# A 256-step GRU, then a feed-forward block with eight routed experts

A Trainium2 kernel in raw Bass, and a series of changes to it. Each change is traced through the code, then its result is given.

The kernel computes the GRU's input gates for eight blocks of 256 columns; block 0 goes to an on-chip buffer, and the later blocks are stored to `gi_d` and loaded back. Each of the 256 steps runs `recur` on the tensor engine, then a vector `step` and a scalar `step` that turn `psG` into the new hidden state, held as fp16 halves in `hst` and in fp32 in `Hs`. The scalar engine's `keep` copies the state into `hb`, and the gate and up matmuls of `ORDER` read it from there, with router weights passing through `psM`. The large weights and `x` are loaded raw and split into fp16 high and low halves, high on the scalar engine and low on the vector engine. All SBUF data lives in one byte arena, and counting semaphores are all that orders the engines and DMAs.

## The inputs

The reference program's inputs, by name, type and shape:

~~~text
x: float32 [8, 256, 512]
cond_2048: float32 [8, 512]
L0_cond_W_ih: float32 [512, 1536]
L0_cond_W_hh: float32 [512, 1536]
L0_cond_b_ih: float32 [1536]
L0_cond_b_hh: float32 [1536]
L0_ffn_w_gate: float32 [512, 8]
L0_ffn_w_gate_up: float32 [8, 512, 512]
L0_ffn_w_down: float32 [8, 256, 512]
L0_ffn_w_sh_gate_up: float32 [512, 2048]
L0_ffn_w_sh_down: float32 [1024, 512]
~~~

## The kernel

This version passes the check below. Parts that the changes do not touch are left out, as marked.

~~~python
from contextlib import ExitStack
import numpy as np
import concourse.bass as bass
from concourse import mybir
ALU = mybir.AluOpType
ACT = mybir.ActivationFunctionType
AX = mybir.AxisListType
F32 = mybir.dt.float32
F16 = mybir.dt.float16
U32 = mybir.dt.uint32
U8 = mybir.dt.uint8
P = 128
B, T, D = 8, 256, 512
KC = 4
E = 8
TB = 32
NBLK = T // TB
N = TB * B
SUB = 16
CH = 2048
SHIFT = 2
A_SH = 2.0 ** -64
A_RT = 2.0 ** -74
CB = 1024.0
ARENA = 212832
PROD = ((0, 0), (0, 1), (1, 0))
GI_QUOTA = 34
FFN_QUOTA = 28
EARLY = 9
NEV = 4
UNITS = [(n, n + 16 if n < 8 else n - 8) for n in range(24)]
def ffn_order():
    out, mm = [], 0
    for n, i in UNITS:
        if n == 1:
            mm += 24
            out.append(("logits", n, mm))
        if n == 7:
            mm += 2
            out.append(("ct", n, mm))
        mm += 24
        out.append(("gu", n, mm))
        if n >= 8 and n % 2 == 0:
            mm += 1
            out.append(("cb", n, mm))
        if n >= 2:
            mm += 12
            out.append(("down", n - 2, mm))
    for n in (22, 23):
        mm += 12
        out.append(("down", n, mm))
    return out, mm
ORDER, BLOCK_MM = ffn_order()
LAG = 8
def adaln_ffn(nc, x, h0, wih, whh, bih, bhh, wr, wgu, wd, ident, iota, y):
    with ExitStack() as ctx:
        arena = ctx.enter_context(nc.sbuf_tensor("arena", [P, ARENA], U8))
        gi_d = nc.dram_tensor("gi_scratch", [NBLK, P, 12, N], F32)
        def psum(name):
            return ctx.enter_context(nc.psum_tensor(name, [P, 512], F32))
        def sem(name):
            return ctx.enter_context(nc.semaphore(name))
        def sems(name, n):
            return [sem(f"{name}{k}") for k in range(n)]
        def view(off, n, dt):
            size = 2 if dt == F16 else 4
            return arena[:, off:off + n * size].bitcast(dt)
        def need(e, s, v):
            if v > 0:
                e.wait_ge(s, v)
# ... lines 71 to 74 left out
        W_HH, W_GU, W_D, W_IH = 0, 12, 60, 72
        X_MAX = W_GU + SHIFT + 16
        D_MAX = W_GU + SHIFT + 32
        U0 = 87 * CH
        def raw(slot, n):
            return view(slot * CH, n * 512, F32)
        def half(slot, part):
            return view(slot * CH + part * 1024, 512, F16)
        gi_2 = view(U0 + 8192, 3072, F32).rearrange("p (s f n) -> p s f n", s=2, f=12)
        hb = [view(U0 + 4096 * k, 2048, F16).rearrange("p (s c n) -> p s c n", s=2, c=KC) for k in range(2)]
        gi = [view(U0 + 8192 + 6144 * k, 1536, F32).rearrange("p (f n) -> p f n", f=12) for k in range(2)]
        xy = view(U0 + 20480, 1024, F32).rearrange("p (c n) -> p c n", c=KC)
        xp_raw = U0 + 20480
        XS = [U0 + 4096, U0 + 24576]
        ev = [view(o, 256, F32) for o in (71 * CH, 71 * CH + 1024, 86 * CH, 86 * CH + 1024)]
        X = [view(o, 256, F32) for o in (U0 + 24576, U0 + 25600, 86 * CH)]
        AH = [view(o, 512, F16).rearrange("p (s n) -> p s n", s=2) for o in (U0 + 26624, U0 + 27648, 86 * CH + 1024)]
        g0 = U0 + 28672
        Tt = view(g0, 576, F32).rearrange("p (f m) -> p f m", f=12)
        g0 += 2304
        Hs, zh, qq, zc, nc1 = [view(g0 + 128 * k, 32, F32) for k in range(5)]
        h0f = qq
        g0 += 640
        Uv = view(g0, 96, F32)
        g0 += 384
        c0 = g0
        idf = view(c0, 128, F32)
        cT = view(c0, 256, F16)
        idh = view(c0 + 512, 128, F16)
        sc = view(c0 + 768, 32, F32)
        iot = view(c0 + 896, 8, F32)
        bi = view(c0 + 928, 12, F32)
        bh = view(c0 + 976, 12, F32)
        bs = view(c0 + 1024, 12, F32)
        wr_h = view(c0 + 1072, 64, F16).rearrange("p (s n) -> p s n", s=2)
        hst = [view(c0 + 1200 + 256 * k, 128, F16).rearrange("p (c q n) -> p c q n", q=4, c=KC) for k in range(2)]
        mx = view(c0 + 1712, 48, F32)
        gcol = view(c0 + 1904, 16, F32)
        rt = view(c0 + 1968, 128, F32)
        wr_raw = rt[:, 0:32]
        cmb = view(c0 + 2480, 32, F16).rearrange("p (t s e) -> p t s e", t=2, s=2)
        idx = view(c0 + 2544, 16, U32)
        sel = view(c0 + 2608, 8, F16)
        assert c0 + 2624 <= ARENA
        def x_raw(k):
            return view(xp_raw + CH * k, 512, F32)
        def x_half(p, k, part):
            return view(XS[p % 2] + CH * k + 1024 * part, 512, F16)
        def of_block(a, b):
            return a[:, 1024 * b:1024 * (b + 1)].rearrange("p (c n) -> p c n", c=KC)
        def c3(a):
            return a.rearrange("p (c b) -> p c b", b=B)
        def col(k):
            return sc[:, k:k + 1]
        Tin = Tt.rearrange("p f (i m) -> p f m i", i=3)
        U3 = c3(Uv)
        Ur, Uz, Un = Uv[:, 0:32], Uv[:, 32:64], Uv[:, 64:96]
        whv = [[view((W_HH + c * 3) * CH, 3 * 1024, F16)
                .rearrange("p (g s c k) -> p g s c k", g=3, s=2, c=KC)[:, :, part] for part in range(2)]
               for c in range(KC)]
        (PX0, PIH, PHH, PR, PH, PX1, PX, PGU, PD) = range(9)
        SX0, SIH, SHH, SR, SH_, SX1, SX, SGU, SD = range(10, 19)
        (C_SH, C_TR, C_TN, C_GI0, C_GI1, C_GI, C_IR, C_MIR, C_TG, C_OUT, C_T0, C_T1) = range(20, 32)
        ld_id, ld_small = sem("ld_id"), sem("ld_small")
        ld_ih, ld_hh, ld_xrest, ld_dmax = sems("ld_ih", 2), sems("ld_hh", 2), sems("ld_xrest", 2), sems("ld_dmax", 2)
        ld_xp = sem("ld_xp")
        ld_gu, ld_early, ld_late = sems("ld_gu", 6), sems("ld_early", 2), sems("ld_late", 3)
        ld_gi, ld_xy, st_y = sems("ld_gi", 2), sem("ld_xy"), sem("st_y")
        st_gi = sems("st_gi", NEV)
        ih_sum, hh_sum, x_sum, d_sum, gu_max = sem("ih_sum"), sem("hh_sum"), sem("x_sum"), sem("d_sum"), sem("gu_max")
        spread_cols, spread_in, spread_max, spread_out, scaled = (
            sem("spread_cols"), sem("spread_in"), sem("spread_max"), sem("spread_out"), sem("scaled"))
        v_chain = sem("v_chain")
        ih_hi, ih_lo, hh_hi, hh_lo, x_hi, x_lo = (sem(s) for s in ("ih_hi", "ih_lo", "hh_hi", "hh_lo", "x_hi", "x_lo"))
        gu_hi, gu_lo, d_hi, d_lo = (sem(s) for s in ("gu_hi", "gu_lo", "d_hi", "d_lo"))
        gi_mm, gi_ev_a, gi_ev_v, bias_ready, h_start, router_w = (
            sem(s) for s in ("gi_mm", "gi_ev_a", "gi_ev_v", "bias_ready", "h_start", "router_w"))
        step_mm, tr_r, tr_zn, red_r, red_zn, g_q, g_w, g_zc, g_zh, g_m, g_H, g_hi, g_lo = (
            sem(s) for s in ("step_mm", "tr_r", "tr_zn", "red_r", "red_zn", "g_q", "g_w", "g_zc", "g_zh", "g_m",
                             "g_H", "g_hi", "g_lo"))
        th_r, th_z, th_n, placed, kept = (sem(s) for s in ("th_r", "th_z", "th_n", "placed", "kept"))
        logit_mm, ct_mm, cb_mm, gate_up, down_mm = (sem(s) for s in ("logit_mm", "ct_mm", "cb_mm", "gate_up", "down_mm"))
        f_gate, f_hi, ct_kept, r_exp = (sem(s) for s in ("f_gate", "f_hi", "ct_kept", "r_exp"))
        f_up1, f_up2, f_cb, f_lo, f_out, combine = (sem(s) for s in ("f_up1", "f_up2", "f_cb", "f_lo", "f_out", "combine"))
        r_chain = sem("r_chain")
        def gi_piece_of(s):
            return (s * SUB * B) // N
        def gi_step(n):
            return (12 * (n - 12) + 12 + LAG) // GI_QUOTA
        def ffn_events(t):
            lo, hi = FFN_QUOTA * (t - TB), FFN_QUOTA * (t - TB + 1)
            if t >= T:
                lo, hi = FFN_QUOTA * (T - TB), 10 ** 6
            return [(b, kind, n) for b in range(NBLK) for kind, n, mm in ORDER if lo <= BLOCK_MM * b + mm + LAG < hi]
        X_STEP = {p: max(0, (144 * (p - 1)) // GI_QUOTA - 3) for p in range(2, NBLK)}
        ROUTER_STAGES = 3
        block = ctx.enter_context(nc.Block())
        @block.sync
        def _(e):
            def load(out, in_, s):
                e.dma_start(out, in_).then_inc(s, 16)
            def piece(w, dst, first, n, s):
                load(raw(dst, n), w[:, 512 * first:512 * (first + n)], s)
            def load_x(p):
                need(e, x_lo, 2 * p)
                load(view(xp_raw, 1024, F32), x[:, 1024 * p:1024 * (p + 1)], ld_xp)
            load(idf, ident, ld_id)
            load_x(0)
            for q in range(2):
                piece(wih, W_IH + SHIFT + 6 * q, 6 * q, 6, ld_ih[q])
            for q in range(2):
                piece(whh, W_HH + SHIFT + 6 * q, 6 * q, 6, ld_hh[q])
            for out, src in ((h0f, h0), (wr_raw, wr), (iot, iota), (bi, bih), (bh, bhh)):
                load(out, src, ld_small)
            load_x(1)
            for q in range(2):
                piece(x, X_MAX + 6 * q, 4 + 6 * q, 6, ld_xrest[q])
            for q in range(2):
                piece(wd, D_MAX + 8 * q, EARLY + 8 * q, (8, 7)[q], ld_dmax[q])
            for q in range(2):
                piece(wgu, W_GU + SHIFT + 8 * q, 8 * q, 8, ld_gu[q])
            e.wait_ge(hh_sum, 1)
            for q in range(2):
                piece(wd, W_D + SHIFT + 5 * q, 5 * q, (5, 4)[q], ld_early[q])
            e.wait_ge(x_sum, 6)
            for q in range(2, 4):
                piece(wgu, W_GU + SHIFT + 8 * q, 8 * q, 8, ld_gu[q])
            load_x(2)
            def load_gi(s):
                off, p = (s * SUB * B) % N, gi_piece_of(s)
                for k in range(NEV):
                    e.wait_ge(st_gi[k], 16 * 3 * p)
                e.wait_ge(g_w, SUB * (s - 1))
                load(gi[s % 2], gi_d[p, :, :, off:off + SUB * B], ld_gi[s % 2])
            for n in range(12, 12 * NBLK):
                if n % 12 == 0 and 2 < n // 12 + 1 < NBLK:
                    load_x(n // 12 + 1)
                e.wait_ge(gi_ev_a, n - 5)
                e.dma_start(gi_d[n // 12, :, n % 12, :], ev[n % NEV]).then_inc(st_gi[n % NEV], 16)
                if n == 38:
                    e.wait_ge(d_sum, 8)
                    for q in range(4, 6):
                        piece(wgu, W_GU + SHIFT + 8 * q, 8 * q, 8, ld_gu[q])
                if n == 72:
                    load_gi(2)
# ... lines 220 to 246 left out
        def _(e):
            def spread_cross(r, k0, nk):
                e.wait_ge(spread_cols, r)
                need(e, ld_id, 16)
                e.matmul(psM[0:nk, 0:128], gcol[:, k0:k0 + nk], idf[:, :], start=True, stop=True).then_inc(spread_in, 1)
            def spread_back(r, nk):
                e.wait_ge(spread_max, r)
                e.matmul(psM[:, 0:nk], mx[0:nk, 40:41].broadcast_to([nk, 128]), idf[0:nk, 0:nk],
                         start=True, stop=True).then_inc(spread_out, 1)
# ... lines 256 to 275 left out
            def all_gates():
                for n in range(12, 12 * NBLK):
                    yield from gates_of(n)
# ... lines 279 to 293 left out
            def combine_t(b):
                e.wait_ge(combine, b + 1)
                for tc in range(2):
                    r = e.matmul(psM[0:16, 128 * tc:128 * tc + 128], cmb[:, tc].rearrange("p s e -> p (s e)"), idh,
                                 start=True, stop=True)
                    if tc == 1:
                        r.then_inc(ct_mm, 1)
                    yield
            def combine_b(b, ex):
                e.wait_ge(ct_kept, b + 1)
                need(e, f_cb, 16 * b + 2 * ex)
                e.matmul(psM[:, 0:N], sel[0:16, ex:ex + 1].broadcast_to([16, 128]), cT[0:16, 0:N],
                         start=True, stop=True).then_inc(cb_mm, 1)
                yield
            def gate_and_up(b, n, i):
                u = 24 * b + n
                hh = hb[b % 2]
                if i < 16:
                    cols = ((4 + i // 2, (i % 2) * 128), (4 + i // 2, 256 + (i % 2) * 128))
# ... lines 313 to 315 left out
                e.wait_ge(kept, TB * (b + 1))
                need(e, f_up2, u - 1)
                if b == 0 and n < 2:
                    e.wait_ge(gi_ev_a, 12 * NBLK - 6)
                for gu, (ex, o) in enumerate(cols):
                    if b == 0:
                        e.wait_ge(gu_lo, 4 * ex + 4)
                    for c in range(KC):
                        for j, (ph, pw) in enumerate(PROD):
                            r = e.matmul(psU[u % 2][:, 256 * gu:256 * gu + N], half(W_GU + ex * 4 + c, pw)[:, o:o + 128],
                                         hh[:, ph, c, 0:N], start=(c == 0 and j == 0), stop=(c == KC - 1 and j == 2))
                            if gu == 1 and c == KC - 1 and j == 2:
                                r.then_inc(gate_up, 1)
                            yield
            def down(b, n, i):
                u, d = 24 * b + n, (i - 16) % 24
                e.wait_ge(f_lo, u + 1)
                if b == 0:
                    e.wait_ge(d_lo, d + 1)
                for hc in range(4):
                    if n == 0:
                        need(e, f_out, 4 * (b - 1) + hc + 1)
                    for j, (pa, pw) in enumerate(PROD):
                        r = e.matmul(psD[hc][:, 0:N], half(W_D + d, pw)[:, hc * 128:hc * 128 + 128], AH[u % 3][:, pa, 0:N],
                                     start=(n == 0 and j == 0), stop=(n == 23 and j == 2))
                        if hc == 3 and j == 2:
                            r.then_inc(down_mm, 1)
                        yield
            def all_ffn():
                for b in range(NBLK):
                    for kind, n, _ in ORDER:
                        i = UNITS[n][1]
                        if kind == "logits":
                            yield from logits(b)
                        elif kind == "gu":
                            yield from gate_and_up(b, n, i)
                        elif kind == "ct":
                            yield from combine_t(b)
                        elif kind == "cb":
                            yield from combine_b(b, i // 2)
                        else:
                            yield from down(b, n, i)
            def recur(t):
                prev = hst[(t + 1) % 2]
                if t == 0:
                    e.wait_ge(hh_lo, 12)
                    e.wait_ge(h_start, 1)
                else:
                    e.wait_ge(g_lo, t)
                for c in range(KC):
                    for part in range(2):
                        for j in range(4):
                            r = e.matmul(psG[32 * j:32 * j + 32, 0:384], prev[:, c].rearrange("p q n -> p (q n)"),
                                         whv[c][part][:, :, :, 32 * j:32 * j + 32], start=(c == 0 and part == 0),
                                         stop=(c == KC - 1 and part == 1), tile_position=(0, 32 * j))
                r.then_inc(step_mm, 1)
            spread_cross(1, PX0, 2)
            spread_back(1, 2)
            for n in range(4):
                for _ in gates_of(n):
                    pass
            spread_cross(2, PHH, 4)
            spread_back(2, 4)
            for n in range(4, 12):
# ... lines 380 to 401 left out
        def _(e):
            chain = [0]
            def link(ins):
                ins.then_inc(v_chain, 1)
                chain[0] += 1
            def linked():
                need(e, v_chain, chain[0])
            def rowmax(out, in_):
                return e.tensor_reduce(out, in_, AX.X, ALU.max, apply_absolute_value=True)
            def floors(k0, nk):
                bits = sc[:, k0:k0 + nk].bitcast(U32)
                linked()
                link(e.tensor_scalar(bits, bits, 0x7F800000, None, ALU.bitwise_and))
                linked()
                link(e.reciprocal(sc[:, 10 + k0:10 + k0 + nk], sc[:, k0:k0 + nk]))
                linked()
                return e.tensor_scalar(sc[:, 10 + k0:10 + k0 + nk], sc[:, 10 + k0:10 + k0 + nk], 2.0 ** 14, None, ALU.mult)
            def spread_rows(r, nk):
                e.wait_ge(spread_in, r)
                e.tensor_reduce(mx[0:nk, 40:41], psM[0:nk, 0:128], AX.X, ALU.max).then_inc(spread_max, 1)
            def spread_scale(r, k0, nk):
                e.wait_ge(spread_out, r)
                link(e.tensor_scalar(sc[:, k0:k0 + nk], psM[:, 0:nk], 2.0 ** -40, None, ALU.max))
            def prod(out, a, b, k):
                linked()
                link(e.scalar_tensor_tensor(out=col(out), in0=col(a), scalar=k, in1=col(b), op0=ALU.mult, op1=ALU.mult))
            def low(src, hi, lo, scale, done_hi, v, done):
                e.wait_ge(done_hi, v)
                e.scalar_tensor_tensor(out=lo, in0=src, scalar=scale, in1=hi, op0=ALU.mult,
                                       op1=ALU.subtract).then_inc(done, 1)
            def low_ih(k):
                low(raw(W_IH + SHIFT + k, 1), half(W_IH + k, 0), half(W_IH + k, 1), col(SIH), ih_hi, k + 1, ih_lo)
            def low_hh(k):
                low(raw(W_HH + SHIFT + k, 1), half(W_HH + k, 0), half(W_HH + k, 1), col(SHH), hh_hi, k + 1, hh_lo)
            def low_x(p, k):
                low(x_raw(k), x_half(p, k, 0), x_half(p, k, 1), col((SX0, SX1, SX)[min(p, 2)]), x_hi, 2 * p + k + 1, x_lo)
            def gates_out(n):
                e.wait_ge(gi_mm, n + 1)
                e.wait_ge(bias_ready, 1)
                e.tensor_scalar(gi_2[:, :, n], gi_ps[n % 6][:, 0:N].rearrange("p (s n) -> p s n", s=2), col(C_GI0),
                                bs[:, n:n + 1], ALU.mult, ALU.add).then_inc(gi_ev_v, 1)
            for k in range(2):
                link(e.memset(hst[k], 0.0))
# ... lines 445 to 450 left out
            linked()
            e.wait_ge(ih_sum, 1)
            rowmax(gcol[:, PIH:PIH + 1], mx[:, 41:44]).then_inc(spread_cols, 1)
            spread_rows(1, 2)
            spread_scale(1, PX0, 2)
# ... lines 456 to 467 left out
            linked()
            e.wait_ge(hh_sum, 1)
            link(rowmax(gcol[:, PHH:PHH + 1], mx[:, 44:46]))
            linked()
            e.wait_ge(ld_xp, 32)
            rowmax(gcol[:, PX1:PX1 + 1], view(xp_raw, 1024, F32)).then_inc(spread_cols, 1)
            spread_rows(2, 4)
            spread_scale(2, PHH, 4)
            linked()
            link(e.tensor_scalar(col(PH), col(PH), 1.0, None, ALU.max))
            floors(PHH, 4).then_inc(scaled, 1)
            e.wait_ge(scaled, 2)
            prod(C_SH, SHH, SH_, 1.0)
            prod(C_TN, PHH, PH, 2.0 ** -28)
            link(e.tensor_tensor(bs[:, 0:8], bi[:, 0:8], bh[:, 0:8], ALU.add))
            link(e.tensor_copy(bs[:, 8:12], bi[:, 8:12]))
            linked()
            link(e.tensor_scalar(bs, bs, col(C_SH), None, ALU.mult))
            linked()
            e.scalar_tensor_tensor(out=col(C_GI0), in0=col(C_T0), scalar=1.0, in1=col(C_SH),
                                   op0=ALU.mult, op1=ALU.mult).then_inc(bias_ready, 1)
            link(e.tensor_scalar(hst[1][:, :, 0], c3(h0f), col(SH_), None, ALU.mult))
            link(e.tensor_scalar(Hs, h0f, col(SH_), None, ALU.mult))
            link(e.memset(nc1, -0.5))
            linked()
            e.tensor_tensor(hst[1][:, :, 2], c3(Hs), hst[1][:, :, 0], ALU.subtract).then_inc(h_start, 1)
            link(e.tensor_scalar(bh, bh, col(C_SH), None, ALU.mult))
            link(e.tensor_scalar(nc1, nc1, col(SH_), None, ALU.mult))
            link(e.tensor_scalar(col(C_TR), col(C_TN), 0.5, None, ALU.mult))
            linked()
            e.tensor_copy(Tt[:, 8:12, 32:40], bh[:, 8:12].rearrange("p (c o) -> p c o", o=1)
                          .broadcast_to([P, KC, B])).then_inc(h_start, 1)
            for k in range(8, 12):
                low_ih(k)
            for k in range(12):
                if k % 2:
                    gates_out(k)
# ... lines 505 to 508 left out
            e.scalar_tensor_tensor(out=col(C_GI1), in0=col(C_T0), scalar=1.0, in1=col(C_SH),
                                   op0=ALU.mult, op1=ALU.mult).then_inc(bias_ready, 1)
            prod(C_IR, PR, PH, 2.0 ** -28)
            prod(C_MIR, PR, PH, -(2.0 ** -28))
            link(e.tensor_scalar(wr_h[:, 0], wr_raw, col(SR), None, ALU.mult))
            e.wait_ge(ld_id, 16)
            link(e.tensor_copy(idh, idf))
            link(e.tensor_tensor(sel[0:16], idf[0:16, 0:8], idf[0:16, 8:16], ALU.add))
            linked()
            e.scalar_tensor_tensor(out=wr_h[:, 1], in0=wr_raw, scalar=col(SR), in1=wr_h[:, 0], op0=ALU.mult,
                                   op1=ALU.subtract).then_inc(router_w, 1)
            for k in range(2):
                low_x(1, k)
            def step(t):
                gt = gi[t // SUB % 2][:, :, (t % SUB) * B:(t % SUB) * B + B]
                new = hst[t % 2]
                e.wait_ge(step_mm, t + 1)
                if t == 0:
                    e.wait_ge(h_start, 2)
                e.transpose(Tt[:, 0:4, 0:32], psG[:, 0:128].rearrange("p (f m) -> p f m", m=32)).then_inc(tr_r, 1)
                e.wait_ge(placed, t + 1)
                e.transpose(Tt[:, 4:12, 0:32], psG[:, 128:384].rearrange("p (f m) -> p f m", m=32)).then_inc(tr_zn, 1)
                e.wait_ge(tr_r, t + 1)
                e.tensor_reduce(U3[:, 0:4], Tin[:, 0:4, 0:B], AX.X, ALU.add).then_inc(red_r, 1)
                e.wait_ge(tr_zn, t + 1)
                e.tensor_reduce(U3[:, 4:12], Tin[:, 4:12, 0:B], AX.X, ALU.add).then_inc(red_zn, 1)
                e.wait_ge(th_r, t + 1)
                e.wait_ge(red_zn, t + 1)
                e.scalar_tensor_tensor(out=qq, in0=Ur, scalar=1.0, in1=Un, op0=ALU.add, op1=ALU.mult).then_inc(g_q, 1)
                e.wait_ge(g_q, t + 1)
                e.scalar_tensor_tensor(out=c3(qq), in0=c3(qq), scalar=0.5, in1=gt[:, 8:12, :],
                                       op0=ALU.mult, op1=ALU.add).then_inc(g_w, 1)
                e.wait_ge(th_z, t + 1)
                e.scalar_tensor_tensor(out=zc, in0=Uz, scalar=-1.0, in1=nc1, op0=ALU.add, op1=ALU.mult).then_inc(g_zc, 1)
                need(e, g_H, t)
                e.scalar_tensor_tensor(out=zh, in0=Uz, scalar=1.0, in1=Hs, op0=ALU.add, op1=ALU.mult).then_inc(g_zh, 1)
                e.wait_ge(th_n, t + 1)
                e.wait_ge(g_zc, t + 1)
                e.tensor_tensor(zc, zc, qq, ALU.mult).then_inc(g_m, 1)
                e.wait_ge(g_m, t + 1)
                e.wait_ge(g_zh, t + 1)
                e.scalar_tensor_tensor(out=Hs, in0=zh, scalar=0.5, in1=zc, op0=ALU.mult, op1=ALU.add).then_inc(g_H, 1)
                need(e, kept, t - 1)
                e.scalar_tensor_tensor(out=new[:, :, 0], in0=c3(zh), scalar=0.5, in1=c3(zc),
                                       op0=ALU.mult, op1=ALU.add).then_inc(g_hi, 1)
                e.wait_ge(g_H, t + 1)
                e.wait_ge(g_hi, t + 1)
                e.tensor_tensor(new[:, :, 2], c3(Hs), new[:, :, 0], ALU.subtract).then_inc(g_lo, 1)
            def maxima(k):
                e.wait_ge(ld_gu[k // 4], 16)
                rowmax(mx[:, k:k + 1], raw(W_GU + SHIFT + 2 * k, 2)).then_inc(gu_max, 1)
            def low_gu(k):
                low(raw(W_GU + SHIFT + k, 1), half(W_GU + k, 0), half(W_GU + k, 1), col(SGU), gu_hi, k + 1, gu_lo)
            def low_d(k):
                low(raw(W_D + SHIFT + k, 1), half(W_D + k, 0), half(W_D + k, 1), col(SD), d_hi, k + 1, d_lo)
            def setup(t):
                if t in X_STEP.values():
                    p = next(p for p in X_STEP if X_STEP[p] == t)
                    if t > 3:
                        for k in range(2):
                            low_x(p, k)
                if t == 1:
                    e.wait_ge(x_sum, 6)
                    rowmax(gcol[:, PX:PX + 1], gcol[:, 10:16]).then_inc(spread_cols, 1)
                if t == 3:
                    spread_rows(3, 1)
                    spread_scale(3, PX, 1)
                    floors(PX, 1).then_inc(scaled, 1)
                    e.wait_ge(scaled, 3)
                    prod(C_T0, PX, PIH, 2.0 ** -28)
                    linked()
                    e.scalar_tensor_tensor(out=col(C_GI), in0=col(C_T0), scalar=1.0, in1=col(C_SH),
                                           op0=ALU.mult, op1=ALU.mult).then_inc(bias_ready, 1)
                    for p in X_STEP:
                        if X_STEP[p] <= 3:
                            for k in range(2):
                                low_x(p, k)
                if t < 16:
                    for k in range(24 * t // 16, 24 * (t + 1) // 16):
                        maxima(k)
                if t == 16:
                    e.wait_ge(gu_max, 24)
                    e.wait_ge(d_sum, 13)
                    link(rowmax(gcol[:, PGU:PGU + 1], mx[:, 0:24]))
                    linked()
                    rowmax(gcol[:, PD:PD + 1], mx[:, 24:37]).then_inc(spread_cols, 1)
                if t == 17:
                    spread_rows(4, 2)
                    spread_scale(4, PGU, 2)
                    floors(PGU, 2).then_inc(scaled, 1)
                    e.wait_ge(scaled, 4)
                    prod(C_TG, PGU, PH, 2.0 ** -29)
                    prod(C_T0, PGU, PH, 2.0 ** 3)
                    prod(C_T1, C_T0, C_T0, 1.0)
                    prod(C_OUT, PD, C_T1, 2.0 ** -13)
                    linked()
                if 18 <= t < TB:
                    for k in range(48 * (t - 18) // 14, 48 * (t - 17) // 14):
                        low_gu(k)
                if TB <= t < TB + 24:
                    low_d(t - TB)
            TC = (slice(0, 8), slice(8, 16))
            m8, pr, p8, t1, t2 = (rt[:, 16 * k:16 * k + 16] for k in range(5))
            fi, w2, sm = rt[:, 80:96], rt[:, 96:112], rt[:, 112:128]
            def pair(a):
                return a.rearrange("p (t e) -> p t e", e=E)
            r_count = [0]
            def rlink(ins):
                ins.then_inc(r_chain, 1)
                r_count[0] += 1
            def rlinked():
                need(e, r_chain, r_count[0])
            def router(b, stage):
# ... lines 622 to 643 left out
                else:
# ... lines 645 to 659 left out
                    rlinked()
                    e.tensor_tensor(cmb[:, :, 1], pair(w2), cmb[:, :, 0], ALU.subtract).then_inc(combine, 1)
            def unit_low(u):
                x_, a_ = X[u % 3], AH[u % 3]
                e.wait_ge(f_hi, u + 1)
                e.tensor_tensor(a_[:, 1], x_, a_[:, 0], ALU.subtract).then_inc(f_lo, 1)
            waiting = []
            def unit_up(b, n):
# ... lines 668 to 670 left out
                e.scalar_tensor_tensor(out=x_, in0=x_, scalar=1.0, in1=ps[:, 0:N], op0=ALU.add,
                                       op1=ALU.mult).then_inc(f_up1, 1)
                if waiting:
                    unit_low(waiting.pop())
                e.wait_ge(f_up1, u + 1)
                e.scalar_tensor_tensor(out=x_, in0=x_, scalar=A_RT if i < 16 else A_SH, in1=ps[:, 256:256 + N],
                                       op0=ALU.mult, op1=ALU.mult).then_inc(f_up2, 1)
                if i < 16:
                    e.wait_ge(f_up2, u + 1)
                    e.wait_ge(cb_mm, 8 * b + i // 2 + 1)
                    e.tensor_tensor(x_, x_, psM[:, 0:N], ALU.mult).then_inc(f_cb, 1)
                waiting.append(u)
            def finish(b, hc):
                e.wait_ge(down_mm, 24 * b + 24)
                e.wait_ge(ld_xy, 16 * (b + 1))
                e.scalar_tensor_tensor(out=xy[:, hc], in0=psD[hc][:, 0:N], scalar=col(C_OUT), in1=xy[:, hc],
                                       op0=ALU.mult, op1=ALU.add).then_inc(f_out, 1)
            for t in range(T + 1):
                if t < T:
# ... lines 690 to 704 left out
        def _(e):
            def high(hi, src, scale, done):
                e.activation(hi, src, ACT.Copy, scale=scale).then_inc(done, 1)
            def high_ih(k):
                e.wait_ge(ld_ih[k // 6], 16)
                need(e, ih_lo, k - SHIFT + 1)
                high(half(W_IH + k, 0), raw(W_IH + SHIFT + k, 1), col(SIH), ih_hi)
            def high_hh(k):
                e.wait_ge(ld_hh[k // 6], 16)
                need(e, hh_lo, k - SHIFT + 1)
                high(half(W_HH + k, 0), raw(W_HH + SHIFT + k, 1), col(SHH), hh_hi)
            def high_x(p, k):
                e.wait_ge(ld_xp, 16 * (p + 1))
                if p == 2:
                    e.wait_ge(scaled, 3)
                need(e, gi_mm, 12 * (p - 1))
                high(x_half(p, k, 0), x_raw(k), col((SX0, SX1, SX)[min(p, 2)]), x_hi)
            def gates_out(n):
                p = n // 12
                cg = col((C_GI0, C_GI1, C_GI)[min(p, 2)])
                ps = gi_ps[n % 6][:, 0:N]
                e.wait_ge(gi_mm, n + 1)
                e.wait_ge(bias_ready, min(p, 2) + 1)
                if p == 0:
                    e.activation(gi_2[:, :, n], ps.rearrange("p (s n) -> p s n", s=2), ACT.Identity, bias=bs[:, n:n + 1],
                                 scale=cg).then_inc(gi_ev_a, 1)
                else:
                    need(e, st_gi[n % NEV], 16 * ((n - 12) // NEV))
                    e.activation(ev[n % NEV], ps, ACT.Identity, bias=bs[:, n % 12:n % 12 + 1], scale=cg).then_inc(gi_ev_a, 1)
            def sum_x(k):
                e.wait_ge(ld_xrest[k // 3], 16)
                e.activation(raw(X_MAX + 2 * k, 2), raw(X_MAX + 2 * k, 2), ACT.Abs,
                             accum_out=gcol[:, 10 + k:11 + k]).then_inc(x_sum, 1)
            junk = raw(W_GU, 2)
            def sum_d(k):
# ... lines 740 to 750 left out
                need(e, d_sum, k)
                e.activation(junk[:, 0:of.shape[-1]], of, ACT.Abs, accum_out=mx[:, 24 + k:25 + k]).then_inc(d_sum, 1)
            e.wait_ge(ld_ih[1], 16)
            e.activation(raw(W_D + 1, 3), raw(W_IH + SHIFT + 9, 3), ACT.Abs, accum_out=mx[:, 42:43]).then_inc(ih_sum, 1)
            e.wait_ge(scaled, 1)
            for k in range(2):
# ... lines 757 to 759 left out
            for q in range(2):
                e.wait_ge(ld_hh[q], 16)
            e.wait_ge(ih_sum, 1)
            e.activation(raw(W_D + 1, 9), raw(W_HH + SHIFT + 3, 9), ACT.Abs, accum_out=mx[:, 45:46]).then_inc(hh_sum, 1)
            for k in range(3):
                sum_x(k)
# ... lines 766 to 772 left out
            def place(t):
                s = t // SUB
                gt = gi[s % 2][:, :, (t % SUB) * B:(t % SUB) * B + B]
                if s < 2:
                    e.wait_ge(gi_ev_a, 6)
                    e.wait_ge(gi_ev_v, 6)
                else:
                    e.wait_ge(ld_gi[s % 2], 16 * (s // 2))
                need(e, red_zn, t)
                e.activation(Tt[:, 0:8, 32:40], gt[:, 0:8], ACT.Copy).then_inc(placed, 1)
            place(0)
            for k in range(2):
                high_x(1, k)
            for k in range(3, 6):
                sum_x(k)
            def step(t):
                e.wait_ge(red_r, t + 1)
                e.activation(Ur, Ur, ACT.Tanh, scale=col(C_TR)).then_inc(th_r, 1)
                e.wait_ge(red_zn, t + 1)
                e.activation(Uz, Uz, ACT.Tanh, scale=col(C_TR)).then_inc(th_z, 1)
                e.wait_ge(g_w, t + 1)
                e.activation(qq, qq, ACT.Tanh, scale=col(C_TN)).then_inc(th_n, 1)
                if t + 1 < T:
                    place(t + 1)
            def keep(t):
                b = t // TB
                tl = (t % TB) * B
                if tl == 0 and b == 1:
                    e.wait_ge(gi_mm, 12 * (NBLK - 1))
                if tl == 0 and b >= 2:
                    e.wait_ge(gate_up, 24 * (b - 1))
                e.wait_ge(g_lo, t + 1)
                e.activation(hb[b % 2][:, :, :, tl:tl + B].rearrange("p s c n -> p c s n"),
                             hst[t % 2].rearrange("p c (s z) n -> p c s z n", s=2)[:, :, :, 0],
                             ACT.Copy).then_inc(kept, 1)
            def high_gu(k):
                e.wait_ge(ld_gu[k // 8], 16)
                if k == 0:
                    e.wait_ge(scaled, 4)
                need(e, gu_lo, k - SHIFT + 1)
                high(half(W_GU + k, 0), raw(W_GU + SHIFT + k, 1), col(SGU), gu_hi)
            def high_d(k):
                if k < EARLY:
                    e.wait_ge(ld_early[k // 5], 16)
                else:
                    e.wait_ge(ld_late[(k - EARLY) // 5], 16)
                need(e, d_lo, k - SHIFT + 1)
                if k == 0:
                    e.wait_ge(gu_lo, 48)
                high(half(W_D + k, 0), raw(W_D + SHIFT + k, 1), col(SD), d_hi)
            def setup(t):
                if t > 3 and t in X_STEP.values():
                    p = next(p for p in X_STEP if X_STEP[p] == t)
                    for k in range(2):
                        high_x(p, k)
                if t == 3:
                    for p in X_STEP:
                        if X_STEP[p] <= 3:
                            for k in range(2):
                                high_x(p, k)
                if t < 13:
                    sum_d(t)
                if 18 <= t < TB:
                    for k in range(48 * (t - 18) // 14, 48 * (t - 17) // 14):
                        high_gu(k)
                if TB <= t < TB + 24:
                    high_d(t - TB)
            def unit_gate(b, n):
                u = 24 * b + n
                e.wait_ge(gate_up, u + 1)
                need(e, f_lo, u - 2)
                if u == 0:
                    e.wait_ge(gi_mm, 12 * NBLK)
                    for k in range(NEV):
                        e.wait_ge(st_gi[k], 16 * 3 * (NBLK - 1))
                e.activation(X[u % 3], psU[u % 2][:, 0:N], ACT.Tanh, scale=col(C_TG)).then_inc(f_gate, 1)
            def unit_high(b, n):
                u, i = 24 * b + n, UNITS[n][1]
                if i < 16:
                    e.wait_ge(f_cb, 16 * b + i + 1)
                else:
                    e.wait_ge(f_up2, u + 1)
                need(e, down_mm, u - 2)
                e.activation(AH[u % 3][:, 0], X[u % 3], ACT.Copy).then_inc(f_hi, 1)
            def router(b):
                m8, pr, sm = rt[:, 0:16], rt[:, 16:32], rt[:, 112:128]
                lg = psM[:, 0:16]
                e.wait_ge(r_chain, 21 * b + 3)
                for k, o in enumerate((slice(0, 8), slice(8, 16))):
                    e.activation(pr[:, o], lg[:, o], ACT.Exp, bias=sm[:, k:k + 1], scale=col(C_IR),
                                 accum_out=sm[:, 2 + k:3 + k]).then_inc(r_exp, 1)
            def keep_ct(b):
                e.wait_ge(ct_mm, b + 1)
                e.activation(cT[0:16, 0:N], psM[0:16, 0:N], ACT.Copy).then_inc(ct_kept, 1)
# ... lines 867 to 883 left out
def kernel(x, cond_2048, L0_cond_W_ih, L0_cond_W_hh, L0_cond_b_ih, L0_cond_b_hh, L0_ffn_w_gate,
# ... lines 885 to 888 left out
    def rows(w):
        k, m = w.shape
        return np.asarray(w).reshape(k // 128, 128, m).transpose(1, 0, 2)
# ... lines 892 to 908 left out
    args = [nc.dram_tensor(n, a.shape, mybir.dt.from_np(a.dtype), kind="ExternalInput").ap()
            for n, a in arrays.items()]
    out = nc.dram_tensor("y", (128, 8192), F32, kind="ExternalOutput").ap()
# ... lines 912 to 916 left out
~~~

## The check

Each version is built for the chip and then run in the instruction-level simulator with its race detector on. The run must end, and the outputs must be finite and agree with the reference within bounds. A version can fail by a data race (a PSUM bank conflict among them), a semaphore race, a deadlock, NaN or inf, wrong values, a read of memory that it has not written, or a refusal by the build. The simulator fills memory that was never written with NaN and refuses most reads of bytes that still belong to an earlier tile.

## Change 1, to the kernel above

~~~diff
--- before.py
+++ after.py
@@ -785,13 +785,17 @@
                 high_x(1, k)
             for k in range(3, 6):
                 sum_x(k)
+            reg_tr, reg_tn = e.alloc_register("reg_tr"), e.alloc_register("reg_tn")
+            e.wait_ge(h_start, 2)
+            e.reg_load(reg_tr, sc[0:1, C_TR:C_TR + 1].bitcast(U32))
+            e.reg_load(reg_tn, sc[0:1, C_TN:C_TN + 1].bitcast(U32))
             def step(t):
                 e.wait_ge(red_r, t + 1)
-                e.activation(Ur, Ur, ACT.Tanh, scale=col(C_TR)).then_inc(th_r, 1)
+                e.activation(Ur, Ur, ACT.Tanh, scale=reg_tr).then_inc(th_r, 1)
                 e.wait_ge(red_zn, t + 1)
-                e.activation(Uz, Uz, ACT.Tanh, scale=col(C_TR)).then_inc(th_z, 1)
+                e.activation(Uz, Uz, ACT.Tanh, scale=reg_tr).then_inc(th_z, 1)
                 e.wait_ge(g_w, t + 1)
-                e.activation(qq, qq, ACT.Tanh, scale=col(C_TN)).then_inc(th_n, 1)
+                e.activation(qq, qq, ACT.Tanh, scale=reg_tn).then_inc(th_n, 1)
                 if t + 1 < T:
                     place(t + 1)
             def keep(t):
@@ -803,7 +807,7 @@
                     e.wait_ge(gate_up, 24 * (b - 1))
                 e.wait_ge(g_lo, t + 1)
                 e.activation(hb[b % 2][:, :, :, tl:tl + B].rearrange("p s c n -> p c s n"),
-                             hst[t % 2].rearrange("p c (s z) n -> p c s z n", s=2)[:, :, :, 0],
+                             hst[t % 2][:, :, 0:3:2],
                              ACT.Copy).then_inc(kept, 1)
             def high_gu(k):
                 e.wait_ge(ld_gu[k // 8], 16)
~~~

The scalar engine's three Tanh activations in step take their scales from registers loaded once from sc on partition 0, and keep reads hst through a strided slice. Two things are to be checked: whether reg_tr and reg_tn hold the finished C_TR and C_TN as float scales valid on every partition, and whether hst[t % 2][:, :, 0:3:2] names the same elements in the same order as before.

`col(C_TN)` is written by `prod(C_TN, PHH, PH, 2.0 ** -28)`, and `col(C_TR)` is half of it. A `linked()` waits for both before the `tensor_copy` that raises `h_start` to 2, so `e.wait_ge(h_start, 2)` sees finished values, and no printed line rewrites columns 21 and 22. `PHH` and `PH` come through `spread_back`, whose broadcast operand gives all 128 partitions one value, so partition 0 holds the common one. `bitcast(U32)` keeps the raw bits, and the Trainium skill's page on ScalarE activation tables gives an immediate scale field as fp32. The wait closes no circle: `place(0)`, earlier on the scalar queue, needs `gi_ev_v` 6, and the vector engine issues those `gates_out` calls after that `tensor_copy`.

`hst[k]` is `p c q n` with q=4 and 8 columns per slot. The old view splits q into s=2, z=2 and takes z=0, which is slots 0 and 2. `0:3:2` also takes slots 0 and 2, with shape [128, 4, 2, 8] and element steps 32, 16 and 1. Order and elements are the same.

Verdict: it passes the check.

Result: the version passed the check.

## Change 2, to the kernel above

~~~diff
--- before.py
+++ after.py
@@ -825,9 +825,9 @@
                     p = next(p for p in X_STEP if X_STEP[p] == t)
                     for k in range(2):
                         high_x(p, k)
-                if t == 3:
+                if t == 7:
                     for p in X_STEP:
-                        if X_STEP[p] <= 3:
+                        if X_STEP[p] <= 7:
                             for k in range(2):
                                 high_x(p, k)
                 if t < 13:
~~~

The scalar engine's grouped high_x calls in setup move from step 3 to step 7 and take every block whose X_STEP is at most 7. Two things are to be checked: whether each high_x(p, k) is issued exactly once and in the order that the x_hi counts assume, and whether the waits among ld_xp, x_lo and x_hi can all be met with low_x left at its steps.

`X_STEP` works out to 1, 5, 9, 13, 18, 22 for blocks 2 to 7. In the scalar engine's `setup` the branch for `t > 3` still issues `high_x(3, k)` at step 5, while the branch at `t == 7` takes blocks 2 and 3. Block 3 is therefore issued twice, and first ahead of block 2, which breaks the count 2 * p + k + 1 in `low_x`.

The vector engine still calls `low_x(2, 0)` in `setup(3)`, waiting for `x_hi` 5. Blocks 0 and 1 give 4, and the one due next, `high_x(2, 0)`, now lies in the scalar `setup(7)`, behind the misplaced `high_x(3, 0)` of `setup(5)`. To get to either the scalar engine must pass `step(4)`, whose first line waits for `red_r` 5. That count comes from the vector `step(4)`, which is queued behind `setup(3)`. Each of the two engines waits for the other, with `x_hi` at 4.

The misplaced `high_x(3, 0)` would also starve: it needs `ld_xp` 64, `load_x(3)` needs `x_lo` 6, and that needs `low_x(2, 1)`. Step 5 is never reached, so the wait in `low_x(2, 0)` stops the kernel first.

Verdict: it deadlocks.

Result: the version deadlocked.

~~~text
DeadlockException: Deadlock detected!
simulate(): machine quiescent with 16 timeline(s) still parked — deadlock:
  Core 0: ACT waits for DVE, DVE waits for ACT.
  Core 0: ACT is stuck at I-28032 (Activation, kernel.py:7
~~~

## Change 3, to the kernel above

~~~diff
--- before.py
+++ after.py
@@ -821,7 +821,7 @@
                     e.wait_ge(gu_lo, 48)
                 high(half(W_D + k, 0), raw(W_D + SHIFT + k, 1), col(SD), d_hi)
             def setup(t):
-                if t > 3 and t in X_STEP.values():
+                if t > 7 and t in X_STEP.values():
                     p = next(p for p in X_STEP if X_STEP[p] == t)
                     for k in range(2):
                         high_x(p, k)
~~~

In the scalar engine's setup, the branch that issues high_x at a block's own X_STEP now requires t > 7 instead of t > 3. Two things are to be checked: whether every block in X_STEP still gets both of its high_x calls from one branch or the other, and whether the x_hi count that each low_x(p, k) waits for is reached.

`X_STEP` is `max(0, (144 * (p - 1)) // GI_QUOTA - 3)` with `GI_QUOTA` 34, which gives 1, 5, 9, 13, 18, 22 for blocks 2 to 7. The scalar branch at `t == 3` takes values of at most 3, so block 2 only. The other branch, now under `t > 7`, fires at 9, 13, 18 and 22, for blocks 4 to 7. Step 5 falls between them, and `high_x(3, 0)` and `high_x(3, 1)` are never issued.

The vector engine's `setup` keeps `t > 3`, so `setup(5)` calls `low_x(3, 0)`, which waits for `x_hi` 7. Blocks 0 to 2 give 6. The next `high_x` is for block 4 in the scalar `setup(9)`, and the scalar engine must first pass `step(6)`, which waits for `red_r` 7. That increment belongs to the vector `step(6)`, queued behind `setup(5)`.

The circle is closed with `x_hi` at 6. `step(6)` also never raises `g_lo` to 7, so the tensor engine parks in `recur(7)` at `e.wait_ge(g_lo, t)`, and the kernel cannot end.

Verdict: it deadlocks.

Result: the version deadlocked.

~~~text
DeadlockException: Deadlock detected!
simulate(): machine quiescent with 51 timeline(s) still parked — deadlock:
  core 0 I-1113: parked on DeviceAcquire { device: Engine { engine: PE, component: WAIT_STAGE }, role: OTHER, parts: DeviceParts { mask: 65535, mode: 0 } }
  core 0 I-1113: parked on SemWait { wait: SyncWait { sync_type: semaphore, id: 169, ant_name: Some("g_lo"), wait_mode: sem_ge_imm, wait_value: Some(7), wait_reg: None }, receive_overhead_ns: 29 }
  core 0 I-1114: parked on DeviceAcquire { device: Engine { engine: PE, component: WAIT_STAGE }, role: OTHER, parts: DeviceParts { mask: 65535, mode: 0 } }
  core 0 I-1115: parked on DeviceAcquire { device: Engine { engine: PE, component: WAIT_STAGE }, role: OTHER, parts: DeviceParts { mask: 65535, mode: 0 } }
[cut]
~~~
